# A change to a kernel

A Trainium2 kernel in raw Bass. Each change is traced through the code before it is run; then its result is given, and at the end why.

## The inputs

From the reference program:

~~~python
kernel_name = 'mk_gps_d2_gnn_r8_13fd0c'
~~~

The reference program's inputs, by name, type and shape:

~~~text
x: float32 [1250, 512]
src: int32 [21250]
dst: int32 [21250]
edge_attr_8: float32 [21250, 8]
L0_gnn_Wq: float32 [512, 512]
L0_gnn_bq: float32 [512]
L0_gnn_Wk: float32 [512, 512]
L0_gnn_bk: float32 [512]
L0_gnn_Wv: float32 [512, 512]
L0_gnn_bv: float32 [512]
L0_gnn_Wo: float32 [512, 512]
L0_gnn_bo: float32 [512]
L0_gnn_ln_att_g: float32 [512]
L0_gnn_ln_att_b: float32 [512]
L0_gnn_ln_ff_g: float32 [512]
L0_gnn_ln_ff_b: float32 [512]
L0_gnn_W1: float32 [1024, 512]
L0_gnn_b1: float32 [1024]
L0_gnn_W2: float32 [512, 1024]
L0_gnn_b2: float32 [512]
L0_mix_Wq: float32 [512, 512]
L0_mix_Wk: float32 [512, 512]
L0_mix_Wv: float32 [512, 512]
L0_mix_W1: float32 [512, 512]
L0_mix_W2: float32 [512, 512]
L0_ffn_W_f: float32 [1024, 512]
L0_ffn_b_f: float32 [512]
L0_ffn_W_i: float32 [1024, 512]
L0_ffn_b_i: float32 [512]
L0_ffn_W_c: float32 [1024, 512]
L0_ffn_b_c: float32 [512]
L0_ffn_W_o: float32 [1024, 512]
L0_ffn_b_o: float32 [512]
L1_gnn_W1: float32 [512, 256]
L1_gnn_b1: float32 [256]
L1_gnn_W2: float32 [256, 512]
L1_gnn_b2: float32 [512]
L1_mix_Wq: float32 [512, 512]
L1_mix_bq: float32 [512]
L1_mix_Wk: float32 [512, 512]
L1_mix_bk: float32 [512]
L1_mix_Wv: float32 [512, 512]
L1_mix_bv: float32 [512]
L1_mix_Wo: float32 [512, 512]
L1_mix_bo: float32 [512]
L1_ffn_Wr0: float32 [512, 4]
L1_ffn_W1_0: float32 [4, 512, 256]
L1_ffn_b1_0: float32 [4, 256]
L1_ffn_W2_0: float32 [4, 256, 512]
L1_ffn_b2_0: float32 [4, 512]
L1_ffn_Wr1: float32 [512, 8]
L1_ffn_W1_1: float32 [8, 512, 256]
L1_ffn_b1_1: float32 [8, 256]
L1_ffn_W2_1: float32 [8, 256, 512]
L1_ffn_b2_1: float32 [8, 512]
~~~

## The kernel

This version passes the check below. Parts that the changes do not touch are left out, as marked.

~~~python
from contextlib import ExitStack, contextmanager
import numpy as np
import concourse.bass as bass
from concourse import mybir
F32 = mybir.dt.float32
F16 = mybir.dt.float16
BF16 = mybir.dt.bfloat16
I32 = mybir.dt.int32
ALU = mybir.AluOpType
ACT = mybir.ActivationFunctionType
AX = mybir.AxisListType
RMAX = bass.bass_isa.ReduceOp.max
P = 128
N = 1250
E = 21250
C = 512
KC = C // P
RT = -(-N // P)
NP = RT * P
LAST = N - (RT - 1) * P
COLS = [(a, min(512, NP - a)) for a in range(0, NP, 512)]
H, D = 8, 64
HID = 1024
ET = -(-E // P)
EP = ET * P
ST = (EP + RT * (P - 1)) // P
# ... lines 27 to 29 left out
class Ctx:
# ... lines 31 to 35 left out
    def semaphore(self, name):
        handle = self.nc.alloc_semaphore(name=name)
        self.used.append(handle)
        yield handle
# ... lines 40 to 44 left out
    def link(self, eng, ins):
        self.chained += 1
        ins.then_inc(self.dve_chain, 1)
        eng.wait_ge(self.dve_chain, self.chained)
def feature_major(ap, k=KC):
    return ap.rearrange("p (k n) -> p k n", k=k)
def products(g, name, groups, evacuate, by="vector", loads=(), ring=4):
    nc = g.nc
    with ExitStack() as ctx:
        banks = [ctx.enter_context(nc.psum_tensor(f"{name}_bank{i}", [P, 512], F32)) for i in range(ring)]
# ... lines 55 to 57 left out
        block = ctx.enter_context(nc.Block())
        @block.tensor
        def _(pe):
            for n, terms in enumerate(groups):
                if n >= ring:
                    pe.wait_ge(emptied, n - ring + 1)
                rows, cols = terms[0][0].shape[-1], terms[0][1].shape[-1]
                for i, (lhsT, rhs) in enumerate(terms):
                    mm = pe.matmul(banks[n % ring][0:rows, 0:cols], lhsT, rhs,
                                   start=(i == 0), stop=(i == len(terms) - 1))
                mm.then_inc(summed, 1)
        def empty(eng):
            for n, terms in enumerate(groups):
                eng.wait_ge(summed, n + 1)
                rows, cols = terms[0][0].shape[-1], terms[0][1].shape[-1]
                evacuate(eng, n, banks[n % ring][0:rows, 0:cols]).then_inc(emptied, 1)
        if by == "vector":
            @block.vector
            def _(dve):
                empty(dve)
        else:
            @block.scalar
            def _(act):
                empty(act)
        if loads:
            @block.sync
            def _(sp):
                for dst, src in loads:
                    sp.dma_start(dst, src).then_inc(loaded, 16)
                sp.wait_ge(loaded, 16 * len(loads))
def transfer(g, name, pairs):
    nc = g.nc
    with g.semaphore(f"{name}_moved") as moved, nc.Block() as block:
        @block.sync
        def _(sp):
            for dst, src in pairs:
                sp.dma_start(dst, src).then_inc(moved, 16)
            sp.wait_ge(moved, 16 * len(pairs))
def on_vector(g, steps):
    with g.nc.Block(no_gpsimd_drain=True) as block:
        @block.vector
        def _(dve):
            for make in steps:
                g.link(dve, make(dve))
def on_scalar(g, name, steps):
    with g.nc.Block(no_gpsimd_drain=True) as block:
        @block.scalar
        def _(act):
            for make in steps:
                make(act)
def transposes(g, name, blocks, dst_of, dtype=F32, per_bank=4, by="vector"):
    nc = g.nc
    ident = g.ident if dtype == F32 else g.ident_bf
    m = blocks[0].shape[-1]
    batches = [blocks[i:i + per_bank] for i in range(0, len(blocks), per_bank)]
    with ExitStack() as ctx:
        banks = [ctx.enter_context(nc.psum_tensor(f"{name}_bank{i}", [P, per_bank, P], dtype)) for i in range(3)]
        turned = ctx.enter_context(g.semaphore(f"{name}_turned"))
        copied = ctx.enter_context(g.semaphore(f"{name}_copied"))
        block = ctx.enter_context(nc.Block(no_gpsimd_drain=True))
        @block.tensor
        def _(pe):
            for j, batch in enumerate(batches):
                if j >= 3:
                    pe.wait_ge(copied, j - 2)
                for i, src in enumerate(batch):
                    last = pe.transpose(banks[j % 3][0:m, i, :], src, ident[:, :])
                last.then_inc(turned, 1)
        def copy_out(eng):
            for j, batch in enumerate(batches):
                eng.wait_ge(turned, j + 1)
                src = banks[j % 3][0:m, 0:len(batch), :]
                if by == "vector":
                    ins = eng.tensor_copy(dst_of(j, len(batch)), src)
                else:
                    ins = eng.activation(dst_of(j, len(batch)), src, ACT.Copy)
                ins.then_inc(copied, 1)
        if by == "vector":
            @block.vector
            def _(dve):
                copy_out(dve)
        else:
            @block.scalar
            def _(act):
                copy_out(act)
def constants(g):
    nc = g.nc
    with g.semaphore("filled") as filled, g.semaphore("cut") as cut, nc.Block() as block:
        @block.gpsimd
        def _(pool):
            pool.memset(g.ident[:, :], 0.0).then_inc(filled, 1)
            pool.memset(g.below[:, :], 1.0).then_inc(filled, 1)
            pool.memset(g.above[:, :], 1.0).then_inc(filled, 1)
# ... lines 151 to 169 stand in the diff
    nc = g.nc
    with ExitStack() as ctx:
        mean = [ctx.enter_context(nc.psum_tensor(f"{name}_mean{c}", [P, 512], F32)) for c in range(len(COLS))]
        var = [ctx.enter_context(nc.psum_tensor(f"{name}_var{c}", [P, 512], F32)) for c in range(len(COLS))]
        if sq is None:
            sq = ctx.enter_context(nc.sbuf_tensor(f"{name}_sq", [P, KC, NP], F32))
        rstd = ctx.enter_context(nc.sbuf_tensor(f"{name}_rstd", [P, NP], F32))
        s_mean = ctx.enter_context(g.semaphore(f"{name}_s_mean"))
        s_centred = ctx.enter_context(g.semaphore(f"{name}_s_centred"))
# ... lines 179 to 185 left out
        block = ctx.enter_context(nc.Block())
# ... lines 187 to 200 left out
        def _(dve):
            for c, (a, w) in enumerate(COLS):
                dve.wait_ge(s_mean, c + 1)
                dve.tensor_tensor(dst[:, :, a:a + w], src[:, :, a:a + w],
                                  mean[c][:, 0:w].unsqueeze(1).broadcast_to([P, KC, w]),
                                  ALU.subtract).then_inc(s_centred, 1)
# ... lines 207 to 209 left out
            for c, (a, w) in enumerate(COLS):
# ... lines 211 to 213 left out
                dve.tensor_tensor(dst[:, :, a:a + w], dst[:, :, a:a + w],
                                  rstd[:, a:a + w].unsqueeze(1).broadcast_to([P, KC, w]),
                                  ALU.mult).then_inc(s_scaled, 1)
        @block.scalar
        def _(act):
            for c, (a, w) in enumerate(COLS):
                act.wait_ge(s_centred, c + 1)
                act.activation(sq[:, :, a:a + w], dst[:, :, a:a + w], ACT.Square).then_inc(s_squared, 1)
# ... lines 222 to 224 left out
            if gain is not None:
                act.wait_ge(s_scaled, len(COLS))
                for k in range(KC):
                    act.activation(dst[:, k, :], dst[:, k, :], ACT.Identity, scale=gain[:, k:k + 1],
                                   bias=shift[:, k:k + 1])
        if loads:
            @block.sync
            def _(sp):
                for d, s in loads:
                    sp.dma_start(d, s).then_inc(loaded, 16)
                sp.wait_ge(loaded, 16 * len(loads))
# ... lines 236 to 240 left out
def where(n):
    m, c = divmod(n, len(COLS))
    return m, slice(COLS[c][0], COLS[c][0] + COLS[c][1])
def tables(g, name, x, weights, biases, outs, relu=False, loads=()):
# ... lines 245 to 247 left out
    with ExitStack() as ctx:
        bank = [ctx.enter_context(nc.psum_tensor(f"{name}_bank{i}", [P, 512], F32)) for i in range(4)]
        row = ctx.enter_context(nc.sbuf_tensor(f"{name}_row", [P, 4, width], F32))
# ... lines 251 to 254 left out
        block = ctx.enter_context(nc.Block())
        @block.tensor
        def _(pe):
            for n, (i, r) in enumerate(jobs):
                if n >= 4:
                    pe.wait_ge(emptied, n - 3)
                for k in range(KC):
                    mm = pe.matmul(bank[n % 4][:, 0:width], x[:, k, r * P:(r + 1) * P], weights[i][:, k, :],
                                   start=(k == 0), stop=(k == KC - 1))
                mm.then_inc(summed, 1)
        @block.vector
        def _(dve):
            for n, (i, r) in enumerate(jobs):
                dve.wait_ge(summed, n + 1)
                if n >= 4:
                    dve.wait_ge(stored[n % 4], 16 * (n // 4))
                ins = dve.tensor_tensor(row[:, n % 4, :], bank[n % 4][:, 0:width], biases[i], ALU.add)
                if relu:
                    g.link(dve, ins)
                    ins = dve.tensor_scalar(row[:, n % 4, :], row[:, n % 4, :], 0.0, None, ALU.max)
                ins.then_inc(emptied, 1)
        @block.sync
        def _(sp):
            for dst, src in loads:
                sp.dma_start(dst, src).then_inc(loaded, 16)
            for n, (i, r) in enumerate(jobs):
                sp.wait_ge(emptied, n + 1)
                sp.dma_start(outs[i][r * P:(r + 1) * P, :], row[:, n % 4, :]).then_inc(stored[n % 4], 16)
            for s in range(4):
                sp.wait_ge(stored[s], 16 * len(range(s, len(jobs), 4)))
            if loads:
                sp.wait_ge(loaded, 16 * len(loads))
def sort_edges(g, src_d, dst_d, attr_d, src_by_tile_d, table, tile_node):
    nc = g.nc
    with ExitStack() as ctx:
        def sb(name, shape, dt=F32):
            return ctx.enter_context(nc.sbuf_tensor(name, shape, dt))
# ... lines 292 to 312 left out
        base = sb("base", [P, RT])
        before = sb("before", [P, RT])
# ... lines 315 to 325 left out
        with g.semaphore("edges_in") as edges_in, nc.Block() as block:
            @block.sync
            def _(sp):
                sp.dma_start(src_i[:, :], src_d).then_inc(edges_in, 16)
                sp.dma_start(dst_i[:, :], dst_d).then_inc(edges_in, 16)
                sp.dma_start(attr[:, :, :], attr_d).then_inc(edges_in, 16)
# ... lines 332 to 351 left out
            def _(pool):
                pool.memset(blank[:, :, 0:1], 255.0)
                pool.memset(blank[:, :, 1:2].bitcast(I32), NP - 1)
                pool.memset(blank[:, :, 2:], 0.0)
        per_bank = 48
        banks_n = -(-ET // per_bank)
        with ExitStack() as inner:
            bank = [inner.enter_context(nc.psum_tensor(f"count_bank{i}", [P, 512], F32)) for i in range(banks_n)]
# ... lines 360 to 363 left out
            def _(sp):
                sp.dma_start(table.rearrange("(p t) f -> p (t f)", p=P),
                             blank[:, :, :].rearrange("p t f -> p (t f)")).then_inc(blanked, 16)
                sp.wait_ge(blanked, 16)
            @block.tensor
            def _(pe):
                for t in range(ET):
                    q = t % per_bank
                    mm = pe.matmul(bank[t // per_bank][:, q * RT:(q + 1) * RT], is_lo[:, t, :],
                                   is_hi_bf[:, t, :], start=True, stop=True)
                    if q == per_bank - 1 or t == ET - 1:
                        mm.then_inc(counted, 1)
# ... lines 376 to 386 left out
        with ExitStack() as inner:
            bank = inner.enter_context(nc.psum_tensor("node_bank", [P, 2, 512], F32))
            summed = inner.enter_context(g.semaphore("node_summed"))
            block = inner.enter_context(nc.Block(no_gpsimd_drain=True))
            @block.tensor
            def _(pe):
                pe.matmul(bank[:, 0, 0:RT], g.ones[:, :], total[:, :], start=True, stop=True)
                pe.matmul(bank[:, 1, 0:RT], g.below[:, :], total[:, :], start=True,
                          stop=True).then_inc(summed, 1)
# ... lines 396 to 434 left out
        with ExitStack() as inner:
# ... lines 436 to 439 left out
            block = inner.enter_context(nc.Block(no_gpsimd_drain=True))
            chunks = [(a, min(KT, ET - a)) for a in range(0, ET, KT)]
            @block.tensor
            def _(pe):
                for t in range(ET):
                    q = t % per_bank
                    mm = pe.matmul(bank[t // per_bank][:, q * 2 * RT:(q + 1) * 2 * RT], is_lo_t[:, t, :],
                                   start[:, t, :, :].rearrange("p a h -> p (a h)"), start=True, stop=True)
                    if q == per_bank - 1 or t == ET - 1:
                        mm.then_inc(found, 1)
            @block.sync
            def _(sp):
                for i, (a, n) in enumerate(chunks):
                    if i >= 2:
                        sp.wait_ge(ranked, i - 1)
                    sp.dma_start(keys[:, i % 2, 0:n * P],
                                 src_by_tile_d[:, a * P:(a + n) * P].partition_broadcast(P)
                                 ).then_inc(keyed[i % 2], 16)
            @block.vector
            def _(dve):
# ... lines 460 to 467 left out
                for i, (a, n) in enumerate(chunks):
                    dve.wait_ge(keyed[i % 2], 16 * (i // 2 + 1))
                    for t in range(a, a + n):
                        ins = dve.scalar_tensor_tensor(same[:, :], keys[:, i % 2, (t - a) * P:(t - a + 1) * P],
# ... lines 472 to 481 left out
        with g.semaphore("scattered") as scattered, nc.Block() as block:
            @block.gpsimd
            def _(pool):
                for t in range(ET):
                    pool.indirect_dma_start(
                        table, bass.IndirectOffsetOnAxis(ap=pos_i[:, t:t + 1], axis=0),
                        edge[:, t, :], None).then_inc(scattered, 16)
                pool.wait_ge(scattered, 16 * ET)
# ... lines 490 to 492 left out
def edge_scores(g, sorted_e, q_table, k_table, score):
    nc = g.nc
    R = 4
    with ExitStack() as ctx:
# ... lines 497 to 502 left out
        gathered = [ctx.enter_context(g.semaphore(f"score_gathered{i}")) for i in range(R)]
        multiplied = ctx.enter_context(g.semaphore("score_multiplied"))
        block = ctx.enter_context(nc.Block())
# ... lines 506 to 519 left out
        def _(dve):
            for i in range(R):
                dve.memset(q_rows[:, i, 0:1], 0.0).then_inc(free, 1)
            with dve.Fori(0, ST - R + 1, R) as t0:
                for i in range(R):
                    t = t0 + i
                    dve.wait_ge(gathered[i], t0 * (32 // R) + 32)
                    dve.tensor_tensor(q_rows[:, i, :], q_rows[:, i, :], k_rows[:, i, :],
                                      ALU.mult).then_inc(multiplied, 1)
# ... lines 529 to 532 left out
def running_max(g, tag, score, start, peak, openness):
# ... lines 534 to 536 left out
    with ExitStack() as ctx:
        def sb(name, shape):
            return ctx.enter_context(nc.sbuf_tensor(f"{tag}_{name}", shape, F32))
# ... lines 540 to 564 left out
        with nc.psum_tensor(f"{tag}_carry_bank", [P, H], F32) as bank, \
                g.semaphore(f"{tag}_carry_turned") as turned, nc.Block(no_gpsimd_drain=True) as block:
            @block.tensor
            def _(pe):
                pe.transpose(bank[:, :], carry_t[:, :], g.ident[0:H, 0:H]).then_inc(turned, 1)
            @block.vector
            def _(dve):
                dve.wait_ge(turned, 1)
                g.link(dve, dve.tensor_copy(carry[:, :], bank[:, :]))
                g.link(dve, dve.tensor_tensor(penalty[:, :, :],
                                              openness[:, :].unsqueeze(1).broadcast_to([P, H, ST]),
                                              carry[:, :].unsqueeze(2).broadcast_to([P, H, ST]), ALU.add))
                dve.tensor_tensor(peak[:, :, :], peak[:, :, :], penalty[:, :, :], ALU.max)
def segment_softmax_weights(g, sorted_e, score, table, p_table):
    nc = g.nc
    with ExitStack() as ctx:
        def sb(name, shape, dt=F32):
            return ctx.enter_context(nc.sbuf_tensor(name, shape, dt))
# ... lines 583 to 592 left out
        weight = sb("weight", [P, ST, H])
        rows = table.rearrange("(p t) f -> p t f", p=P)
        with g.semaphore("key_cleared") as cleared, g.semaphore("keys_in") as keys_in, nc.Block() as block:
            @block.vector
            def _(dve):
                dve.memset(edge_key_i[:, :], -1).then_inc(cleared, 1)
            @block.sync
            def _(sp):
                sp.wait_ge(cleared, 1)
                sp.dma_start(edge_key_i[1:P, 0:1].bitcast(F32), rows[0:P - 1, ST - 1, 1:2],
                             allow_slow_non_contiguous=True).then_inc(keys_in, 16)
                sp.dma_start(edge_key_i[0:P - 1, 1:2].bitcast(F32), rows[1:P, 0, 1:2],
                             allow_slow_non_contiguous=True).then_inc(keys_in, 16)
                sp.wait_ge(keys_in, 32)
# ... lines 607 to 626 left out
        with g.semaphore("weighed") as weighed, g.semaphore("weights_out") as out, nc.Block() as block:
            @block.scalar
            def _(act):
                act.activation(weight[:, :, :].rearrange("p t h -> p h t"), s_f[:, :, :],
                               ACT.Exp).then_inc(weighed, 1)
            @block.sync
            def _(sp):
                sp.wait_ge(weighed, 1)
                sp.dma_start(p_table.rearrange("(p t) h -> p (t h)", p=P),
                             weight[:, :, :].rearrange("p t h -> p (t h)")).then_inc(out, 16)
                sp.wait_ge(out, 16)
def aggregate(g, name, lo, dst, tile_node, rows_table, width, weight, acc):
    nc = g.nc
    R = 4
    extra = H if weight is not None else 1
    W = width + extra
    with ExitStack() as ctx:
        def sb(n, shape, dt=F32):
            return ctx.enter_context(nc.sbuf_tensor(f"{name}_{n}", shape, dt))
        def sem(n):
            return ctx.enter_context(g.semaphore(f"{name}_{n}"))
# ... lines 648 to 650 left out
        banks = [ctx.enter_context(nc.psum_tensor(f"{name}_bank{i}", [P, 1024], F32)) for i in range(R)]
        free, indexed, ready, summed, added = sem("free"), sem("indexed"), sem("ready"), sem("summed"), sem("added")
        passed = sem("passed")
        gathered = [sem(f"gathered{i}") for i in range(R)]
        block = ctx.enter_context(nc.Block())
        @block.gpsimd
        def _(pool):
            with pool.Fori(0, ST - R + 1, R) as t0:
                for i in range(R):
                    t = t0 + i
                    wait_apart(pool, passed, free, t + 1)
                    pool.tensor_copy(idx[:, i:i + 1], dst[:, bass.ds(t, 1)]).then_inc(indexed, 1)
# ... lines 663 to 667 left out
        def _(dve):
            g.link(dve, dve.memset(acc[:, :], 0.0))
            for i in range(R):
                dve.memset(rows[:, i, width:], 1.0).then_inc(free, 1)
            def prepare(t0, i):
                t = t0 + i
                if weight is None:
                    dve.wait_ge(free, t + 1)
                else:
                    dve.wait_ge(gathered[i], t0 * (16 // R) + 16)
                    w_t = weight[:, bass.ds(t, 1), :].rearrange("p a h -> p (a h)")
                    dve.tensor_tensor(rows[:, i, 0:width].rearrange("p (h d) -> p h d", h=H),
                                      rows[:, i, 0:width].rearrange("p (h d) -> p h d", h=H),
                                      w_t.unsqueeze(2).broadcast_to([P, H, D]), ALU.mult)
# ... lines 682 to 700 stand in the diff
                for i in range(R):
                    pe.wait_ge(ready, t0 + i + 1)
                    if weight is None:
                        pe.wait_ge(gathered[i], t0 * (16 // R) + 16)
                    for a in range(0, W, 512):
                        b = min(W, a + 512)
                        mm = pe.matmul(banks[i][:, a:b], onehot[:, i, :], rows[:, i, a:b], start=True, stop=True)
                    mm.then_inc(summed, 1)
def kernel_body(nc, d, out):
    g = Ctx(nc)
    with ExitStack() as life:
        def sb(name, shape, dt=F32, scope=life):
            return scope.enter_context(nc.sbuf_tensor(name, shape, dt))
        def dram(name, shape, dt=F32):
            return nc.dram_tensor(name, shape, dt).ap()
        g.dve_chain = life.enter_context(nc.semaphore("dve_chain"))
        g.ident = sb("ident", [P, P])
        g.ident_bf = sb("ident_bf", [P, P], BF16)
        g.below = sb("below", [P, P])
        g.above = sb("above", [P, P])
        g.mean = sb("mean", [P, P])
# ... lines 722 to 728 stand in the diff
        q_table = dram("q_table", (NP, C))
        k_table = dram("k_table", (NP, C))
        v_table = dram("v_table", (NP, C))
        r_table = dram("r_table", (NP, 256))
        table = dram("edge_table", (ST * P, FIELDS))
        p_table = dram("p_table", (ST * P, H))
        constants(g)
        with ExitStack() as s0:
            tile_f = sb("tile_f", [1, ST], scope=s0)
            g.tile_numbers = sb("tile_numbers", [1, ST], scope=s0)
            tile_i = sb("tile_i", [1, ST], I32, scope=s0)
            with nc.Block() as block:
                @block.gpsimd
                def _(pool):
                    pool.iota(tile_i[:, :], pattern=[[1, ST]], base=0, channel_multiplier=0)
# ... lines 744 to 770 left out
        with ExitStack() as s0:
            by_tile = sb("by_tile", [P, ST, FIELDS], scope=s0)
            weight = sb("weight_t", [P, ST, H], scope=s0)
# ... lines 774 to 778 left out
        with ExitStack() as s0:
# ... lines 780 to 793 left out
            gate = sb("gate", [P, 2, 512], scope=s0)
# ... lines 795 to 807 left out
            def add_att(dve, n, bank):
                m, cs = where(n)
# ... lines 810 to 814 left out
            with ExitStack() as s1:
                banks = [s1.enter_context(nc.psum_tensor(f"ff1_bank{i}", [P, 512], F32)) for i in range(4)]
                summed = s1.enter_context(g.semaphore("ff1_summed"))
                gated = s1.enter_context(g.semaphore("ff1_gated"))
                emptied = s1.enter_context(g.semaphore("ff1_emptied"))
                groups = linear(w1, feat, HID)
                block = s1.enter_context(nc.Block(no_gpsimd_drain=True))
                @block.tensor
                def _(pe):
                    for n, terms in enumerate(groups):
                        if n >= 4:
                            pe.wait_ge(emptied, n - 3)
                        for i, (lhsT, rhs) in enumerate(terms):
                            mm = pe.matmul(banks[n % 4][:, 0:rhs.shape[-1]], lhsT, rhs, start=(i == 0),
                                           stop=(i == KC - 1))
                        mm.then_inc(summed, 1)
                @block.scalar
                def _(act):
                    for n in range(len(groups)):
                        m, cs = where(n)
                        w = cs.stop - cs.start
                        act.wait_ge(summed, n + 1)
                        if n >= 2:
                            act.wait_ge(emptied, n - 1)
                        act.activation(gate[:, n % 2, 0:w], banks[n % 4][:, 0:w], ACT.Sigmoid,
                                       bias=b1[:, m:m + 1]).then_inc(gated, 1)
                @block.vector
                def _(dve):
                    for n in range(len(groups)):
                        m, cs = where(n)
                        w = cs.stop - cs.start
                        dve.wait_ge(gated, n + 1)
                        dve.scalar_tensor_tensor(hid[:, m, cs], banks[n % 4][:, 0:w], b1[:, m:m + 1],
                                                 gate[:, n % 2, 0:w], ALU.add, ALU.mult).then_inc(emptied, 1)
            def add_ff(dve, n, bank):
                m, cs = where(n)
# ... lines 851 to 860 left out
        with g.semaphore("result_out") as done, nc.Block() as block:
            @block.sync
            def _(sp):
                sp.dma_start(out, x[:, :, :].rearrange("p k n -> p (k n)")).then_inc(done, 16)
                sp.wait_ge(done, 16)
def linear_attention_0(g, d, x, xn):
    nc = g.nc
    with ExitStack() as s0:
        def sb(name, shape, dt=F32, scope=s0):
            return scope.enter_context(nc.sbuf_tensor(name, shape, dt))
# ... lines 871 to 881 left out
        flat = lambda w: w[:, :, :].rearrange("p k n -> p (k n)")
# ... lines 883 to 909 left out
        products(g, "m_context",
                 [[(rows[:, r, k * P:(k + 1) * P], v[:, r, :]) for r in range(RT)] for k in range(KC)],
                 lambda e, n, bank: e.tensor_scalar(context[:, n, :], bank, ksum[:, n:n + 1], None, ALU.mult))
        y, u = v[:, :, :].rearrange("p r c -> p (r c)").rearrange("p (k n) -> p k n", k=KC), feat
        def residual(dve, n, bank):
            m, cs = where(n)
            return dve.tensor_tensor(y[:, m, cs], bank, xn[:, m, cs], ALU.add)
        products(g, "m_attn", linear(context, qt), residual)
        products(g, "m_w1", linear(wa, y),
                 lambda e, n, bank: e.tensor_copy(u[:, where(n)[0], where(n)[1]], bank))
        def add_out(dve, n, bank):
            m, cs = where(n)
            return dve.tensor_tensor(x[:, m, cs], bank, x[:, m, cs], ALU.add)
        products(g, "m_w2", linear(wb, u), add_out)
        on_vector(g, [lambda dve: dve.tensor_tensor(x[:, :, :], x[:, :, :], y, ALU.add)])
# ... lines 925 to 936 stand in the diff
        with ExitStack() as s1:
            wh = sb("l_wh", [P, KC, M16, P], scope=s1)
# ... lines 939 to 946 stand in the diff
                                              ALU.max, apply_absolute_value=True),
                lambda dve: dve.tensor_scalar(top[:, 0:1], top[:, 0:1], 2.0 ** -20, None, ALU.max)])
            with nc.Block() as block:
                @block.gpsimd
                def _(pool):
                    pool.partition_all_reduce(top[:, 1:2], top[:, 0:1], P, RMAX)
            on_vector(g, [
                lambda dve: dve.tensor_scalar(bits[:, :], top[:, 1:2].bitcast(I32), 23, None,
                                              ALU.logical_shift_right),
                lambda dve: dve.tensor_copy(expo[:, :], bits[:, :]),
                lambda dve: dve.tensor_scalar(expo[:, :], expo[:, :], -1.0, 127.0 + 127 + 13, ALU.mult, ALU.add),
# ... lines 958 to 965 left out
                lambda dve: dve.tensor_scalar(scale_x[:, :], scale[:, 0:2], H_SCALE, None, ALU.mult)])
            parts = []
            for part in range(2):
                for k in range(KC):
                    for gate in range(GATES):
                        v = wh[:, k, :, :].rearrange("p (j q) n -> p j q n", q=GATES)[:, :, gate, :]
                        o = w16[:, :, k, :, :].rearrange("p a (j q) n -> p a j q n", q=GATES)[:, :, :, gate, :]
                        s = scale[:, 0:1] if gate < 3 else scale[:, 1:2]
                        if part == 0:
                            parts.append(lambda dve, o=o, v=v, s=s: dve.tensor_scalar(
                                o[:, 0], v, s, None, ALU.mult))
                        else:
# ... lines 978 to 997 stand in the diff
        c = sb("l_c", [P, KC])
        tc = sb("l_tc", [P, KC])
        banks = [[s0.enter_context(nc.psum_tensor(f"l_bank{i}{q}", [P, 512], F32)) for q in range(2)]
                 for i in range(2)]
        def pair(name):
            return [s0.enter_context(g.semaphore(f"l_{name}{q}")) for q in range(2)]
# ... lines 1004 to 1036 stand in the diff
        def _(act):
            act.preload_act_table(ACT.Tanh)
# ... lines 1039 to 1085 stand in the diff
    flat = lambda w: w[:, :, :].rearrange("p k n -> p (k n)")
    W = 257
    with ExitStack() as s0:
        def sb(name, shape, dt=F32, scope=s0):
            return scope.enter_context(nc.sbuf_tensor(name, shape, dt))
        w1 = sb("c_w1", [P, KC, 256])
        b1 = sb("c_b1", [P, 256])
        w2 = sb("c_w2", [P, 2, C])
        b2 = sb("c_b2", [1, C])
        r = sb("c_r", [P, RT, 256])
        rt = sb("c_rt", [P, 2, NP])
        edges_t = sb("c_edges_t", [1, NP])
# ... lines 1098 to 1110 left out
        groups = [[(w2[:, k, m * P:(m + 1) * P], rt[:, k, a:a + n]) for k in range(2)]
                  + [(b2[:, m * P:(m + 1) * P], edges_t[:, a:a + n])] for m in range(KC) for a, n in COLS]
        def add(dve, n, bank):
            m, cs = where(n)
            return dve.tensor_tensor(x[:, m, cs], bank, x[:, m, cs], ALU.add)
        products(g, "c_w2_gemm", groups, add)
    g.end_phase()
    with ExitStack() as s0:
        def sb(name, shape, dt=F32, scope=s0):
            return scope.enter_context(nc.sbuf_tensor(name, shape, dt))
# ... lines 1121 to 1131 left out
        def q_parts(dve, n, bank):
            m, cs = where(n)
# ... lines 1134 to 1155 left out
        products(g, "a_kv_gemm", pairs + sums, diagonal)
        over = [[(kv[:, j, :], q[:, j, a:a + n])] for j in range(KC) for a, n in COLS]
        under = [[(ks[:, j, :], q[:, j, a:a + n])] for j in range(KC) for a, n in COLS]
        products(g, "a_under", under,
                 lambda e, n, bank: e.tensor_scalar(inv[:, where(n)[0], where(n)[1]], bank, 1e-6, None, ALU.add))
        on_vector(g, [lambda dve: dve.reciprocal(inv[:, :, :], inv[:, :, :])])
        products(g, "a_over", over,
                 lambda e, n, bank: e.tensor_tensor(o[:, where(n)[0], where(n)[1]], bank,
                                                    inv[:, where(n)[0], where(n)[1]], ALU.mult))
        def add_o(dve, n, bank):
            m, cs = where(n)
            return dve.scalar_tensor_tensor(x[:, m, cs], bank, bo[:, m:m + 1], x[:, m, cs], ALU.add, ALU.add)
# ... lines 1168 to 1173 stand in the diff
        experts(g, d, 1, 8, y, xn)
        on_vector(g, [lambda dve: dve.tensor_tensor(x[:, :, :], x[:, :, :], xn[:, :, :], ALU.add)])
def experts(g, d, level, n_e, src, dst):
    nc = g.nc
    F = 256 // P
    with ExitStack() as s0:
        def sb(name, shape, dt=F32):
            return s0.enter_context(nc.sbuf_tensor(f"e{level}_{name}", shape, dt))
        wr, w1, w2 = sb("wr", [P, KC, n_e]), sb("w1", [P, n_e, KC, 256]), sb("w2", [P, n_e, F, C])
# ... lines 1183 to 1224 left out
        y_bank = [s0.enter_context(nc.psum_tensor(f"e{level}_y{m}", [P, 512], F32)) for m in range(KC)]
        h_bank = [s0.enter_context(nc.psum_tensor(f"e{level}_h{f}", [P, 512], F32)) for f in range(F)]
# ... lines 1227 to 1229 left out
        block = s0.enter_context(nc.Block(no_gpsimd_drain=True))
# ... lines 1231 to 1266 left out
        def _(act):
            for n, (a, w, e) in enumerate(turns):
# ... lines 1269 to 1274 left out
                for f in range(F):
                    ins = act.activation(masked[:, n % 2, f, 0:w], masked[:, n % 2, f, 0:w], ACT.Relu,
                                         bias=b1[:, e * F + f:e * F + f + 1])
                ins.then_inc(sem["relu"], 1)
        @block.vector
        def _(dve):
            for n, (a, w, e) in enumerate(turns):
                dve.wait_ge(sem["copied"], n + 1)
                dve.wait_ge(sem["hidden"], n + 1)
                for f in range(F):
                    ins = dve.tensor_tensor(masked[:, n % 2, f, 0:w], h_bank[f][:, 0:w], m_all[:, n % 2, 0:w],
                                            ALU.mult)
                ins.then_inc(sem["masked"], 1)
# ... lines 1288 to 1290 left out
                for f in range(F):
                    ins = dve.tensor_tensor(hid[:, n % 2, f, 0:w], masked[:, n % 2, f, 0:w],
                                            p_all[:, n % 2, 0:w], ALU.mult)
                ins.then_inc(sem["weighed"], 1)
                if e == n_e - 1:
                    dve.wait_ge(sem["summed"], n + 1)
                    for m in range(KC):
                        ins = dve.tensor_copy(dst[:, m, a:a + w], y_bank[m][:, 0:w])
                    ins.then_inc(sem["stored"], 1)
def kernel(**inputs):
# ... lines 1301 to 1303 left out
    def weight(w):
        return w.reshape(-1, P, w.shape[-1]).transpose(1, 0, 2).reshape(P, -1)
# ... lines 1306 to 1315 left out
    attr = np.zeros((EP, H), np.float32)
    attr[:E] = a["edge_attr_8"]
    L = {"x": weight(x.T), "src": src.reshape(P, ET), "dst": dst.reshape(P, ET),
         "attr": attr.reshape(P, ET * H), "src_by_tile": src.reshape(P, ET).T.reshape(1, -1)}
    for n in "qkv":
        L[f"g_W{n}"] = weight(a[f"L0_gnn_W{n}"].T)
        L[f"g_b{n}"] = row(a[f"L0_gnn_b{n}"])
    L["g_Wo"], L["g_bo"] = weight(a["L0_gnn_Wo"].T), column(a["L0_gnn_bo"])
    L["g_W1"], L["g_b1"] = weight(a["L0_gnn_W1"].T), column(a["L0_gnn_b1"])
    L["g_W2"], L["g_b2"] = weight(a["L0_gnn_W2"].T), column(a["L0_gnn_b2"])
    for n in ("ln_att_g", "ln_att_b", "ln_ff_g", "ln_ff_b"):
        L[n] = column(a[f"L0_gnn_{n}"])
# ... lines 1328 to 1334 stand in the diff
    L["c_W2"], L["c_b2"] = weight(a["L1_gnn_W2"]), row(a["L1_gnn_b2"])
    for n in "qkvo":
        L[f"a_W{n}"] = weight(a[f"L1_mix_W{n}"].T)
        L[f"a_b{n}"] = (row if n in "kv" else column)(a[f"L1_mix_b{n}"])
    for i in range(2):
        n_e = a[f"L1_ffn_Wr{i}"].shape[1]
        L[f"e_Wr{i}"] = weight(a[f"L1_ffn_Wr{i}"])
        L[f"e_W1_{i}"] = a[f"L1_ffn_W1_{i}"].reshape(n_e * KC, P, 256).transpose(1, 0, 2).reshape(P, -1)
        L[f"e_b1_{i}"] = column(a[f"L1_ffn_b1_{i}"].reshape(-1))
        L[f"e_W2_{i}"] = a[f"L1_ffn_W2_{i}"].reshape(n_e * 2, P, C).transpose(1, 0, 2).reshape(P, -1)
        L[f"e_b2_{i}"] = a[f"L1_ffn_b2_{i}"]
# ... lines 1346 to 1355 left out
~~~

## The check

Each version is built for the chip and then run in the instruction-level simulator with its race detector on. The run must end, and the outputs must be finite and agree with the reference within bounds. A version can fail by a data race, a semaphore race, a deadlock, NaN or inf, wrong values, a read of memory that it has not written, or a refusal by the build. The simulator fills memory that was never written with NaN and refuses most reads of bytes that still belong to an earlier tile.

## Change 1, to the kernel above

~~~diff
--- before.py
+++ after.py
@@ -151,19 +151,16 @@
             pool.memset(g.mean[:, :], 1.0 / C).then_inc(filled, 1)
             pool.memset(g.ones[:, :], 1.0).then_inc(filled, 1)
             pool.iota(g.numbers[:, :], pattern=[[1, P]], base=0, channel_multiplier=0).then_inc(filled, 1)
-            pool.memset(g.sel[:, :, :], 0.0).then_inc(filled, 1)
-            pool.wait_ge(filled, 7)
+            pool.wait_ge(filled, 6)
             pool.affine_select(out=g.ident[:, :], in_=g.ident[:, :], compare_op=ALU.not_equal, fill=1.0,
                                base=0, pattern=[[-1, P]], channel_multiplier=1).then_inc(cut, 1)
             pool.affine_select(out=g.below[:, :], in_=g.below[:, :], compare_op=ALU.is_gt, fill=0.0,
                                base=0, pattern=[[1, P]], channel_multiplier=-1).then_inc(cut, 1)
             pool.affine_select(out=g.above[:, :], in_=g.above[:, :], compare_op=ALU.is_gt, fill=0.0,
                                base=0, pattern=[[-1, P]], channel_multiplier=1).then_inc(cut, 1)
-            pool.affine_select(out=g.sel[:, :, :], in_=g.sel[:, :, :], compare_op=ALU.not_equal, fill=1.0,
-                               base=0, pattern=[[-1, 8], [0, P]], channel_multiplier=1).then_inc(cut, 1)
         @block.vector
         def _(dve):
-            dve.wait_ge(cut, 4)
+            dve.wait_ge(cut, 3)
             dve.tensor_copy(g.ident_bf[:, :], g.ident[:, :])
             dve.tensor_copy(g.numbers_f[:, :], g.numbers[:, :])
 def layer_norm(g, name, src, dst, gain=None, shift=None, loads=(), sq=None):
@@ -682,19 +679,21 @@
                     dve.tensor_copy(rows[:, i, width:], w_t)
                 dve.tensor_scalar(onehot[:, i, :], g.numbers_f[:, :], lo[:, bass.ds(t, 1)], None,
                                   ALU.is_equal).then_inc(ready, 1)
-            def add(t0, i):
+            def add(t0, i, nodes):
                 t = t0 + i
-                node = dve.value_load(tile_node[0:1, bass.ds(t, 1)], min_val=0, max_val=RT - 1)
+                node = nodes[i]
                 dve.wait_ge(summed, t + 1)
                 dve.wait_ge(free, t + R)
                 at = acc[:, bass.ds(node * W, W)]
                 dve.tensor_tensor(at, at, banks[i][:, 0:W], ALU.add).then_inc(free, 1)
             with dve.Fori(0, ST - R + 1, R) as t0:
+                nodes = [dve.value_load(tile_node[0:1, bass.ds(t0 + i, 1)], min_val=0, max_val=RT - 1)
+                         for i in range(R)]
                 prepare(t0, 0)
                 for i in range(1, R):
                     prepare(t0, i)
-                    add(t0, i - 1)
-                add(t0, R - 1)
+                    add(t0, i - 1, nodes)
+                add(t0, R - 1, nodes)
         @block.tensor
         def _(pe):
             with pe.Fori(0, ST - R + 1, R) as t0:
@@ -722,7 +721,6 @@
         g.ones = sb("ones", [P, P])
         g.numbers = sb("numbers", [P, P], I32)
         g.numbers_f = sb("numbers_f", [P, P])
-        g.sel = sb("sel", [8, 8, P])
         tile_node = sb("tile_node", [1, ST], I32)
         lo_t = sb("lo_t", [P, ST])
         dst_t = sb("dst_t", [P, ST], I32)
@@ -925,12 +923,12 @@
 GATES = 4
 M16 = KC * GATES
 H_SCALE = 2.0 ** 13
+EARLY = 6
 def lstm(g, d, x, h):
     nc = g.nc
     with ExitStack() as s0:
         def sb(name, shape, dt=F32, scope=s0):
             return scope.enter_context(nc.sbuf_tensor(name, shape, dt))
-        xp = sb("l_xp", [P, NP, M16])
         w16 = sb("l_w16", [P, 2, KC, M16, P], F16)
         scale = sb("l_scale", [P, 3])
         scale_x = sb("l_scale_x", [P, 2])
@@ -939,8 +937,7 @@
             top = sb("l_top", [P, 2], scope=s1)
             bits = sb("l_bits", [P, 1], I32, scope=s1)
             expo = sb("l_expo", [P, 1], scope=s1)
-            squares = xp[:, :, :].rearrange("p n m -> p (n m)")[:, 0:KC * NP].rearrange("p (k n) -> p k n", k=KC)
-            layer_norm(g, "l_ln", x, h, sq=squares,
+            layer_norm(g, "l_ln", x, h,
                        loads=[(wh[:, :, :, :].rearrange("p k m n -> p (k m n)"), d["l_Wh"])])
             on_vector(g, [
                 lambda dve: dve.tensor_reduce(top[:, 0:1], wh[:, :, :, :].rearrange("p k m n -> p (k m n)"), AX.X,
@@ -978,20 +975,36 @@
                             parts.append(lambda dve, o=o, v=v, s=s: dve.scalar_tensor_tensor(
                                 o[:, 1], v, s, o[:, 0], ALU.mult, ALU.subtract))
             on_vector(g, parts)
+        xs = sb("l_xs", [P, N, M16, 2], BF16)
+        xl = sb("l_xl", [P, N, M16], BF16)
         with ExitStack() as s1:
-            wx = sb("l_wx", [P, KC, GATES * C], scope=s1)
+            wx = sb("l_wx", [P, KC, C], scope=s1)
             bias = sb("l_bias", [P, M16], scope=s1)
-            transfer(g, "l_wx_in", [(wx[:, :, :].rearrange("p k n -> p (k n)"), d["l_Wx"]), (bias[:, :], d["l_b"])])
-            groups = [[(wx[:, k, gate * C + j * P:gate * C + (j + 1) * P], h[:, k, a:a + n]) for k in range(KC)]
-                      for j in range(KC) for gate in range(GATES) for a, n in COLS]
-            def scaled(dve, n, bank):
-                m, cs = where(n)
-                s = scale_x[:, 0:1] if m % GATES < 3 else scale_x[:, 1:2]
-                return dve.tensor_scalar(xp[:, cs, m], bank, bias[:, m:m + 1], s, ALU.add, ALU.mult)
-            products(g, "l_xproj", groups, scaled)
+            full = sb("l_full", [P, 512], scope=s1)
+            flat = lambda w: w[:, :, :].rearrange("p k n -> p (k n)")
+            transfer(g, "l_b_in", [(bias[:, :], d["l_b"])])
+            for gate in range(GATES):
+                transfer(g, f"l_wx_in{gate}", [(flat(wx), d[f"l_Wx{gate}"])])
+                groups = [[(wx[:, k, j * P:(j + 1) * P], h[:, k, a:a + n]) for k in range(KC)]
+                          for j in range(KC) for a, n in COLS]
+                def split(dve, n, bank, gate=gate):
+                    j, cs = where(n)
+                    cs = slice(cs.start, min(cs.stop, N))
+                    m, w = j * GATES + gate, cs.stop - cs.start
+                    s = scale_x[:, 0:1] if gate < 3 else scale_x[:, 1:2]
+                    f = full[:, 0:w]
+                    g.link(dve, dve.tensor_scalar(f, bank[:, 0:w], bias[:, m:m + 1], s, ALU.add, ALU.mult))
+                    g.link(dve, dve.tensor_copy(xs[:, cs, m, 0], f))
+                    g.link(dve, dve.tensor_tensor(f, f, xs[:, cs, m, 0], ALU.subtract))
+                    g.link(dve, dve.tensor_copy(xs[:, cs, m, 1], f))
+                    ins = dve.tensor_tensor(xl[:, cs, m], f, xs[:, cs, m, 1], ALU.subtract)
+                    g.link(dve, ins)
+                    return dve.memset(full[0:1, 0:1], 0.0)
+                products(g, f"l_xproj{gate}", groups, split)
         hp = sb("l_hp", [P, 2, KC, 2], F16)
-        z = sb("l_z", [P, 2, 2, 8])
-        th = sb("l_th", [P, 2, 2, 8])
+        z = sb("l_z", [P, 2, M16])
+        th = sb("l_th", [P, 2, M16])
+        hf = sb("l_hf", [P, KC])
         gi = sb("l_gi", [P, KC])
         gf = sb("l_gf", [P, KC])
         go = sb("l_go", [P, KC])
@@ -1004,33 +1017,39 @@
         s_gates, s_sum, s_tanh, s_terms, s_cell, s_tcell, s_full, s_h = [
             pair(n) for n in ("gates", "sum", "tanh", "terms", "cell", "tcell", "full", "h")]
         block = s0.enter_context(nc.Block(no_gpsimd_drain=True))
+        CHUNKS = [slice(0, 3), slice(3, 4)]
+        BLOCKS = [slice(0, 12), slice(12, 16)]
         @block.tensor
         def _(pe):
             def step(t, par):
                 def block_of(k, ms, signal=None):
                     for m in ms:
-                        q, c0 = m // 8, 2 * (m % 8)
+                        q = 0 if m < BLOCKS[0].stop else 1
+                        c0 = 2 * (m - BLOCKS[q].start)
                         for part in range(2):
                             mm = pe.matmul(banks[par][q][:, c0:c0 + 2], w16[:, part, k, m, :], hp[:, par, k, :],
                                            start=False, stop=signal is not None, skip_group_check=True)
                     if signal is not None:
                         mm.then_inc(signal, 1)
-                for q in range(2):
-                    pe.matmul(banks[par][q][:, 0:16].rearrange("p (m two) -> p m two", two=2)[:, :, 0],
-                              g.ident[:, :], xp[:, bass.ds(t, 1), 8 * q:8 * q + 8].rearrange("p a m -> p (a m)"),
+                for q, ms in enumerate(BLOCKS):
+                    w = 2 * (ms.stop - ms.start)
+                    pe.matmul(banks[par][q][:, 0:w], g.ident_bf[:, :],
+                              xs[:, bass.ds(t, 1), ms, :].rearrange("p a m b -> p (a m b)"),
                               start=True, stop=False, skip_group_check=True)
+                    pe.matmul(banks[par][q][:, 0:w].rearrange("p (m two) -> p m two", two=2)[:, :, 0],
+                              g.ident_bf[:, :], xl[:, bass.ds(t, 1), ms].rearrange("p a m -> p (a m)"),
+                              start=False, stop=False, skip_group_check=True)
                 pe.wait_ge(s_h[0], t + 1)
-                block_of(0, range(0, 8))
-                block_of(1, range(0, 8))
-                block_of(0, range(8, 12))
+                block_of(0, range(0, 12))
+                block_of(1, range(0, 12))
+                block_of(2, range(0, EARLY))
                 pe.wait_ge(s_h[1], t + 1)
-                block_of(2, range(0, 8))
-                block_of(3, range(0, 8), s_gates[0])
-                block_of(0, range(12, 16))
-                block_of(1, range(8, 16))
-                block_of(2, range(8, 16))
-                block_of(3, range(8, 16), s_gates[1])
-            with pe.Fori(0, N, 2) as t:
+                block_of(2, range(EARLY, 12))
+                block_of(3, range(0, 12), s_gates[0])
+                for k in range(3):
+                    block_of(k, range(12, 16))
+                block_of(3, range(12, 16), s_gates[1])
+            with pe.Fori(0, N - 1, 2) as t:
                 step(t, 0)
                 step(t + 1, 1)
         @block.scalar
@@ -1039,47 +1058,47 @@
             def step(t, par):
                 for q in range(2):
                     act.wait_ge(s_sum[q], t + 1)
-                    act.activation(th[:, par, q, :], z[:, par, q, :], ACT.Tanh,
+                    act.activation(th[:, par, BLOCKS[q]], z[:, par, BLOCKS[q]], ACT.Tanh,
                                    scale=scale[:, 2:3]).then_inc(s_tanh[q], 1)
                     act.wait_ge(s_cell[q], t + 1)
-                    act.activation(tc[:, 2 * q:2 * q + 2], c[:, 2 * q:2 * q + 2], ACT.Tanh,
+                    act.activation(tc[:, CHUNKS[q]], c[:, CHUNKS[q]], ACT.Tanh,
                                    scale=0.5).then_inc(s_tcell[q], 1)
-            with act.Fori(0, N, 2) as t:
+            with act.Fori(0, N - 1, 2) as t:
                 step(t, 0)
                 step(t + 1, 1)
         @block.vector
         def _(dve):
             g.link(dve, dve.memset(c[:, :], 0.0))
-            dve.memset(hp[:, 0, 0:2, :], 0.0).then_inc(s_h[0], 1)
-            dve.memset(hp[:, 0, 2:4, :], 0.0).then_inc(s_h[1], 1)
+            dve.memset(hp[:, 0, CHUNKS[0], :], 0.0).then_inc(s_h[0], 1)
+            dve.memset(hp[:, 0, CHUNKS[1], :], 0.0).then_inc(s_h[1], 1)
             def step(t, par):
                 for q in range(2):
-                    two = slice(2 * q, 2 * q + 2)
-                    gate = th[:, par, q, :].rearrange("p (j q) -> p j q", q=GATES)
+                    js = CHUNKS[q]
+                    w = 2 * (BLOCKS[q].stop - BLOCKS[q].start)
+                    gate = th[:, par, BLOCKS[q]].rearrange("p (j q) -> p j q", q=GATES)
                     dve.wait_ge(s_gates[q], t + 1)
-                    dve.tensor_reduce(z[:, par, q, :],
-                                      banks[par][q][:, 0:16].rearrange("p (m two) -> p m two", two=2), AX.X,
+                    dve.tensor_reduce(z[:, par, BLOCKS[q]],
+                                      banks[par][q][:, 0:w].rearrange("p (m two) -> p m two", two=2), AX.X,
                                       ALU.add).then_inc(s_sum[q], 1)
                     dve.wait_ge(s_tanh[q], t + 1)
-                    dve.scalar_tensor_tensor(gi[:, two], gate[:, :, 1], 1.0, gate[:, :, 3], ALU.add, ALU.mult)
-                    dve.scalar_tensor_tensor(gf[:, two], gate[:, :, 0], 1.0, c[:, two], ALU.add,
+                    dve.scalar_tensor_tensor(gi[:, js], gate[:, :, 1], 1.0, gate[:, :, 3], ALU.add, ALU.mult)
+                    dve.scalar_tensor_tensor(gf[:, js], gate[:, :, 0], 1.0, c[:, js], ALU.add,
                                              ALU.mult).then_inc(s_terms[q], 1)
-                    dve.tensor_scalar(go[:, two], gate[:, :, 2], H_SCALE / 2, H_SCALE / 2, ALU.mult, ALU.add)
+                    dve.tensor_scalar(go[:, js], gate[:, :, 2], H_SCALE / 2, H_SCALE / 2, ALU.mult, ALU.add)
                     dve.wait_ge(s_terms[q], t + 1)
-                    dve.scalar_tensor_tensor(c[:, two], gf[:, two], 0.5, gi[:, two], ALU.mult,
+                    dve.scalar_tensor_tensor(c[:, js], gf[:, js], 0.5, gi[:, js], ALU.mult,
                                              ALU.add).then_inc(s_cell[q], 1)
                     dve.wait_ge(s_tcell[q], t + 1)
-                    dve.tensor_tensor(hp[:, 1 - par, two, 0], go[:, two], tc[:, two], ALU.mult)
-                    dve.tensor_tensor(h[:, two, bass.ds(t, 1)].rearrange("p j a -> p (j a)"), go[:, two],
-                                      tc[:, two], ALU.mult).then_inc(s_full[q], 1)
+                    dve.tensor_tensor(hf[:, js], go[:, js], tc[:, js], ALU.mult)
+                    dve.tensor_tensor(hp[:, 1 - par, js, 0], go[:, js], tc[:, js], ALU.mult).then_inc(s_full[q], 1)
                     dve.wait_ge(s_full[q], t + 1)
-                    dve.tensor_tensor(hp[:, 1 - par, two, 1],
-                                      h[:, two, bass.ds(t, 1)].rearrange("p j a -> p (j a)"),
-                                      hp[:, 1 - par, two, 0], ALU.subtract).then_inc(s_h[q], 1)
-            with dve.Fori(0, N, 2) as t:
+                    dve.tensor_tensor(hp[:, 1 - par, js, 1], hf[:, js],
+                                      hp[:, 1 - par, js, 0], ALU.subtract).then_inc(s_h[q], 1)
+                    dve.tensor_copy(h[:, js, bass.ds(t, 1)].rearrange("p j a -> p (j a)"), hf[:, js])
+            with dve.Fori(0, N - 1, 2) as t:
                 step(t, 0)
                 step(t + 1, 1)
-            dve.wait_ge(s_h[1], N + 1)
+            g.link(dve, dve.memset(gi[:, :], 0.0))
             dve.scalar_tensor_tensor(x[:, :, 0:N], h[:, :, 0:N], 1.0 / H_SCALE, x[:, :, 0:N], ALU.mult, ALU.add)
 def layer_1(g, d, x, xn, lo_t, dst_t, tile_node, r_table):
     nc = g.nc
@@ -1168,6 +1187,14 @@
         products(g, "a_wo_gemm", linear(wo, o), add_o)
     with ExitStack() as s0:
         y = s0.enter_context(nc.sbuf_tensor("e_y", [P, KC, NP], F32))
+        g.sel = s0.enter_context(nc.sbuf_tensor("e_sel", [8, 8, P], F32))
+        with g.semaphore("sel_cleared") as cleared, nc.Block() as block:
+            @block.gpsimd
+            def _(pool):
+                pool.memset(g.sel[:, :, :], 0.0).then_inc(cleared, 1)
+                pool.wait_ge(cleared, 1)
+                pool.affine_select(out=g.sel[:, :, :], in_=g.sel[:, :, :], compare_op=ALU.not_equal, fill=1.0,
+                                   base=0, pattern=[[-1, 8], [0, P]], channel_multiplier=1)
         layer_norm(g, "ln2", x, xn)
         g.end_phase()
         experts(g, d, 0, 4, xn, y)
@@ -1328,7 +1355,8 @@
     for n in ("Wq", "Wk", "Wv", "W1", "W2"):
         L[f"m_{n}"] = weight(a[f"L0_mix_{n}"].T)
     order = "fioc"
-    L["l_Wx"] = weight(np.concatenate([a[f"L0_ffn_W_{n}"][:C] for n in order], 1))
+    for i, n in enumerate(order):
+        L[f"l_Wx{i}"] = weight(a[f"L0_ffn_W_{n}"][:C])
     L["l_Wh"] = weight(np.stack([a[f"L0_ffn_W_{n}"][C:].reshape(C, KC, P) for n in order], 2).reshape(C, -1))
     L["l_b"] = np.stack([a[f"L0_ffn_b_{n}"].reshape(KC, P) for n in order], 1).reshape(M16, P).T
     L["c_W1"], L["c_b1"] = weight(a["L1_gnn_W1"]), row(a["L1_gnn_b1"])
~~~

### Trace

1. Hunks in order.
   - `constants`: drops the `g.sel` memset and select; `filled` target 7→6, `cut` target 4→3.
   - `aggregate`: four `value_load`s at the head of the loop body.
   - `kernel_body`: `g.sel` leaves the long-lived buffers.
   - `lstm` head: `xp` goes; `layer_norm` allocates its own `sq`.
   - Projection: `xs`, `xl` in BF16, `wx` per gate, `full`, and `split` with links.
   - Recurrence: `CHUNKS`/`BLOCKS` split 12+4, flat `z`/`th`, new `hf`, a new matmul pair, loop bound `N - 1`, new tail.
   - `layer_1`: `e_sel` built before `layer_norm(g, "ln2", ...)`. Host: `l_Wx0..3`.

2. Constants. The `filled` increments are ident, below, above, mean, ones, numbers: six. `cut` has three selects. Both targets match.

3. `aggregate`. `nodes[i]` loads `tile_node` at t0+i, for t0 = 0, 4, ..., 172 (ST = 22646//128 = 176), so the last index is 175. Nothing in this block writes `tile_node`. `add` still waits `summed` t+1 and `free` t+R, so the read-modify-write of `acc` keeps its order. Four values stay live instead of one, a small register growth.

4. Space, since 120000 bytes replace 81920. Could the peak miss the about 208 KiB (224−16 KiB) of the Trainium skill's SBUF page? Constants: seven 512-byte buffers plus 256 give 3840. `tile_node`, `lo_t`, `dst_t`: 3×704 = 2112. `x` and `h`: 2×20480 = 40960. `w16`: 2·4·16·128·2 = 32768. `scale`, `scale_x`: about 64 when padded. `xs`: 1250·32·2 = 80000; `xl`: 40000. `wx`: 8192, `bias`: 64, `full`: 2048. The sum is 210048, about 2.9 KB under. The allocation lines of `x` and `h` are left out, so this rests on the two having their natural size and nothing else being live. The old 4096-byte `sel` would have overrun; it is gone. The layer-norm phase holds `wh`, `sq` and `rstd` but not yet `xs`, and is far smaller.

5. Projection data. Each gate has 12 groups: j 0..3 by three column ranges. The last range starts at 1024, stops at min(1280, 1250), w = 226. Do all of `xs` and `xl` get written? m = 4j+gate reaches 0..15, and rows 0..1249 are covered. The host's `l_Wx{i}` is [P, 4·512], matching `wx`, and its column j·P equals the old gate·C + j·P. `transfer` waits on its DMA and sits in its own block, so reloading `wx` follows the earlier matmuls.

6. `split` ordering. Each of the tensor_scalar, copy, subtract, copy and subtract is linked, so every read of `f` or `xs` follows a completed write. The returned memset of `full[0:1, 0:1]` takes `emptied`. The next group's tensor_scalar overwrites that element with no wait on the memset. Is that an unordered pair? Both are writes by VectorE, whose queue the skill gives as strict FIFO with a start-to-start drain; its PSUM and Vector pages warn about a same-engine read-after-write, and no read lies between these two. The passing `same[:, :]` loop likewise writes one scratch at each t, with its trailing lines left out. The bank was read by the first linked instruction, so `emptied` is honest.

7. Precision. The first BF16 part, the residual's BF16 part and the second residual hold about 24 bits together. The identity in BF16 is exact, and PSUM adds in FP32. The values remain those of `xp`.

8. PSUM start bits. For q=0, w = 24: the first identity matmul writes columns 0..23 with `start=True`, clearing the bank and setting every column. The `xl` matmul adds on 12 even columns; the weight matmuls then add on pairs at c0 = 0..22. For q=1, w = 8 and c0 = 0..6. No column misses a set bit, and the dtypes pair bf16 with bf16, fp16 with fp16.

9. Matmul coverage. k=0 and 1: m 0..11; k=2: 0..5, then 6..11; k=3: 0..11 signals `s_gates[0]`. Then k 0..2 with 12..15, and k=3 with 12..15 signals `s_gates[1]`. All 64 pairs occur. Only k=3 needs chunk 1, and it comes after `s_h[1]`; k 0..2 come after `s_h[0]`, which now covers chunks 0..2.

10. Trips. `range(0, 1249, 2)` gives 0..1248, 625 passes, all 1250 steps. At t=0 `s_h` is 1 from the memsets. Vector step t leaves it at t+2. At t=600 PE waits 601, supplied by step 599. At t=1249 it waits 1250, supplied by step 1248. No cycle: gates→sum→tanh→terms→cell→tcell→full→h.

11. Bank reuse. Step t+1's starting matmuls write `banks[1-par]`. PE passed `s_h[1] >= t+1` in step t, which step t−1 gave after reducing both banks. The DVE meanwhile reads `banks[par]`, other banks.

12. `hp` reuse. Step t writes `hp[:, 1-par]`, last read by PE in step t−1. `s_gates[0] >= t+1` comes from a later matmul, and matmuls complete in order. Closed.

13. `hf`. Its write has no increment, but the next VectorE instruction takes `s_full`, and FIFO completion carries it; the wait precedes both readers. The copy into `h` then has no signal. Does the final `h` read see it stale? `g.link(dve, dve.memset(gi, ...))` follows all copies, and its wait stands before the read. The next `hf` overwrite is a write after a read in one FIFO.

14. `z`, `th`, `tc`, `c`: `s_tanh` guards z's reuse, `s_tcell` guards c, and `s_cell` of the next step follows the `s_full` wait after `tc` was read. Slices 0:12 and 12:16 divide by 4 into 3 and 1 columns, matching `js`.

15. `e_sel`. The memset is waited on before the select; the plain `nc.Block()` has the gpsimd drain, ending before `experts`. Its 4096 bytes were already present in that phase before. Extra semaphores from four projections are roughly a dozen; the release lines are left out.

16. Weighing. The riskiest new access is the final read of `h` after its unsignalled copies, closed by the linked memset of `gi`. The residual concerns are the 2.9 KB space margin and the unlinked rewrite of `full`. No fault was established, so a pass is forecast.

Verdict before the run: it passes the check (chance of passing: 84 in 100).

### Result

The version failed with a data race.

~~~text
RaceCondition: Single-core race (core 0)
WRITE(l_full) without proper synchronization with prior op WRITE(l_full) which is DVE instruction #1625, but this WRITE is only synchronized with DVE instructions through #1624.
Prior Instruction I-5312 : DVE Memset wait:S[dve_chain]>=332 out=[dt.float32@l_full_set:[[512, 1], [1, 1]]] mode=Const constant=0  update:S[l_xproj0_emptied]++1
Current Instruction I-5314 : DVE TensorScalarPtr wait:S[l_xproj0_summed]>=2 out=[dt.float32@l_full_set:[[512, 128], [1, 512]]] in=[dt.float32@l_xproj0_bank1_set:[[512, 128], [1, 512]], dt.float32@l_bias_set:[[16, 128], [1, 1]], dt.float32@l_scale_x_set:[[2, 128], [1, 1]]] op0=AluOpType.add reverse0=False op1=AluOpType.mult reverse1=False apply_transpose=False is_tensor_scalar_addr=False is_scalar_tensor_tensor=False is_tensor_tensor_scan=False negate_second_output=False  update:S[dve_chain]++1
~~~

## Trying a fix

Step 6 names this pair of writes but excuses it. The prior instruction, I-5312 or DVE #1625, is the memset of `full[0:1, 0:1]` that `split` returns for group 0; it only increments `l_xproj0_emptied`. The current one, I-5314, is group 1's `tensor_scalar`, which waits for `l_xproj0_summed` at 2 and rewrites all 512 columns. Its engine last waited for `dve_chain` at 332, so it is ordered only through #1624, the linked subtract into `xl`. The added line `return dve.memset(full[0:1, 0:1], 0.0)` sets this off. The carrier of `emptied` must write bytes the next group does not touch before a linked wait. A separate one-element buffer does that, keeping every link. No other printed place shows this slip.

~~~diff
--- before.py
+++ after.py
@@ -982,4 +982,5 @@
             bias = sb("l_bias", [P, M16], scope=s1)
             full = sb("l_full", [P, 512], scope=s1)
+            mark = sb("l_mark", [1, 1], scope=s1)
             flat = lambda w: w[:, :, :].rearrange("p k n -> p (k n)")
             transfer(g, "l_b_in", [(bias[:, :], d["l_b"])])
@@ -1000,5 +1001,5 @@
                     ins = dve.tensor_tensor(xl[:, cs, m], f, xs[:, cs, m, 1], ALU.subtract)
                     g.link(dve, ins)
-                    return dve.memset(full[0:1, 0:1], 0.0)
+                    return dve.memset(mark[0:1, 0:1], 0.0)
                 products(g, f"l_xproj{gate}", groups, split)
         hp = sb("l_hp", [P, 2, KC, 2], F16)
~~~

The next `tensor_scalar` then meets only linked accesses of `full`. Successive memsets of `mark` have five linked waits between them, each on an instruction later than the earlier memset. The new buffer adds at most 32 padded bytes to step 4's 210048, below about 212,800. The remaining risk is a second fault in the recurrence or its tail, which this race may have hidden; its printed waits appear complete. Chance of passing: 86 in 100.

The patched version passed the check.

The run confirms that the patched version passes the check; it was not run on a chip. The patch cures the fault: `full` is rewritten only after linked accesses. It gives up a small buffer and no part of the change. "The carrier of `emptied` must write bytes the next group does not touch before a linked wait" is too strong: a wait by the evacuating engine on `emptied`, in `empty`, would also supply the order.

## Why change 1 failed

The message shows the rule: of two VectorE writes to the same bytes, the later must come behind a wait or an explicit drain that covers the earlier. The wait for `l_xproj0_summed` at 2 comes after the memset but does not cover it, since `pe` waits for `emptied` only from group 4 on. Before the change, `scaled` had no scratch buffer, and each group wrote its own part of `xp`.

Harm on a chip is unclear. The Trainium skill's Vector page says that the drain is no visibility fence, and the stale data it reports there comes from reads after writes; the pair here is two writes.

The trace in hindsight. Step 6 saw that the next `tensor_scalar` "overwrites that element with no wait on the memset". It then closed the question with FIFO issue and the drain, assuming without checking that two writes on one engine need no semaphore. The printed `g.link` exists to wait between VectorE instructions, and `split` links every instruction except the memset. The comparison with `same[:, :]` proved nothing, since its surrounding lines are left out. Step 6 also credits the PSUM page with a warning about a same-engine read after a write; that warning stands on the Vector page, while the PSUM page warns of an increment on a nop that can fire while a matmul is in flight.

Step 13 used a like argument for the next overwrite of `hf`. The closure is in the code: before that overwrite VectorE waits on `s_terms[q]`, incremented by a later VectorE instruction than the copy into `h`.

Step 16 named the rewrite of `full` as a residual concern but did not follow it. The sum in step 4 recounts to 210048. With 32 bytes for `mark`, the patched version comes to 210080 by the same count, still below about 212,800.

To carry over. When a helper reuses one scratch buffer across calls and its last write signals only a semaphore that another engine waits on, check that a wait on the writing engine covers that write before the next call overwrites the buffer. A wait for a later compute instruction of that engine covers it too. This checker does not accept queue order alone between two VectorE writes to the same bytes.
